# A change to a kernel

A Trainium2 kernel in raw Bass for eight cores. Each change is traced through the code before it is run; then its result is given, and at the end why.

## The inputs

The reference program's inputs, by name, type and shape, before any split over the cores:

~~~text
L0_attn_x: float32 [4, 4096, 2048]
L0_attn_Wq: float32 [2048, 2048]
L0_attn_Wk: float32 [512, 2048]
L0_attn_Wv: float32 [512, 2048]
L0_attn_Wo: float32 [2048, 2048]
L0_attn_lambda_q1: float32 [64]
L0_attn_lambda_k1: float32 [64]
L0_attn_lambda_q2: float32 [64]
L0_attn_lambda_k2: float32 [64]
L0_attn_ln_w: float32 [128]
L0_ffn_shared_w1: float32 [2, 2048, 1408]
L0_ffn_shared_b1: float32 [2, 1408]
L0_ffn_shared_w2: float32 [2, 1408, 2048]
L0_ffn_shared_b2: float32 [2, 2048]
L0_ffn_routed_w1: float32 [16, 2048, 1408]
L0_ffn_routed_b1: float32 [16, 1408]
L0_ffn_routed_w2: float32 [16, 1408, 2048]
L0_ffn_routed_b2: float32 [16, 2048]
L0_ffn_centroids: float32 [16, 2048]
L0_ffn_bias: float32 [16]
~~~

## The kernel

This version passes the check below. Parts that the changes do not touch are left out, as marked.

~~~python
import math
import contextlib
import numpy as np
import ml_dtypes
import concourse.bass as bass
import concourse.mybir as mybir
from concourse.bass_utils import run_bass_kernel_spmd
F32 = mybir.dt.float32
BF16 = mybir.dt.bfloat16
I32 = mybir.dt.int32
AF = mybir.ActivationFunctionType
ALU = mybir.AluOpType
AX = mybir.AxisListType
P = 128
D = 2048
T = 4096
OWN = 2048
DFF = 1408
NRE = 16
NSH = 2
# ... lines 21 to 27 left out
TS = 256
NT = 47
# ... lines 30 to 37 stand in the diff
    xseq = nc.dram_tensor("xseq", [T, D], F32, kind="ExternalInput").ap()
    wqT = nc.dram_tensor("wqT", [D, D], F32, kind="ExternalInput").ap()
    wkT = nc.dram_tensor("wkT", [D, 512], F32, kind="ExternalInput").ap()
# ... lines 41 to 50 left out
    ident_in = nc.dram_tensor("ident", [P, P], BF16, kind="ExternalInput").ap()
# ... lines 52 to 54 left out
    tile_in = nc.dram_tensor("tileno", [P, NT], F32, kind="ExternalInput").ap()
    exp_in = nc.dram_tensor("expno", [P, NRE], F32, kind="ExternalInput").ap()
    row1_in = nc.dram_tensor("row1", [P, FC], F32, kind="ExternalInput").ap()
# ... lines 58 to 75 stand in the diff
    passing = []
    def passing_sem(name):
        passing.append(nc.alloc_semaphore(name=name))
        return passing[-1]
    def glob(name, shape, dt=F32):
        return es.enter_context(nc.sbuf_tensor(name, shape, dt))
    ident = glob("g_ident", [P, P], BF16)
# ... lines 83 to 195 left out
    s_slot0 = sem("slots_zeroed")
    s_acc0 = sem("sums_zeroed")
# ... lines 198 to 286 left out
            def to_fm(n):
                G = n // 2
                for part in range(2):
                    eng.wait_ge(s_tr[part], n + 1)
                    if n % 2 == 1 and G >= 2:
                        eng.wait_ge(s_vmm, 2 * (G - 1))
                    eng.tensor_copy(
                        out=xf4[:, xf_place(n), 8 * part:8 * part + 8, :],
                        in_=psT[part].ap().rearrange("p (c f) -> p c f", f=128),
                    ).then_inc(s_ev[part], 1)
# ... lines 297 to 306 left out
            def transposes(n):
                eng.wait_ge(s_xln, n + 1)
                for part in range(2):
                    if n >= 1:
                        eng.wait_ge(s_ev[part], n)
                    for c in range(8):
                        ins = eng.transpose(
                            out=psT[part][:, c * 128:(c + 1) * 128],
                            in_=xln[:, (8 * part + c) * 128:(8 * part + c + 1) * 128],
                            identity=ident[:])
                    ins.then_inc(s_tr[part], 1)
# ... lines 318 to 395 left out
    s2 = lambda name, shape, dt=F32: es2.enter_context(nc.sbuf_tensor(name, shape, dt))
# ... lines 397 to 400 left out
    qb = [s2(f"p2_q{i}", [P, 512], BF16) for i in range(NQB)]
    pb = [s2(f"p2_p{i}", [P, 1024], BF16) for i in range(4)]
    dif = s2("p2_dif", [P, 1024])
# ... lines 404 to 409 stand in the diff
    lrms = s2("p2_lrms", [P, 8])
    rrms = s2("p2_rrms", [P, 8])
    ysb = s2("p2_ysb", [P, D])
# ... lines 413 to 416 left out
    rsy = s2("p2_rsy", [P, 1])
    S_ps = p2t("p2_s", [P, 2048])
    pv_ps = p2t("p2_pv", [P, 1536])
# ... lines 420 to 425 stand in the diff
    s_msk = sem("masked")
# ... lines 427 to 454 left out
    NU = 64
    first_step = [0]
    first_mask = [0]
    for U in range(NU):
# ... lines 459 to 465 left out
    with nc.Block("ph2") as blk:
# ... lines 467 to 470 left out
        def wo_chunk(U):
            w = U - WO_LAG
# ... lines 473 to 478 stand in the diff
            for U in range(NU):
                upto = PIECES1 + (NPIECE - PIECES1) * first_step[U + 1] // first_step[NU]
                eng.wait_ge(s_exp, first_step[U] + 1)
# ... lines 482 to 492 stand in the diff
                eng.wait_ge(s_qst[i], 16 * 16)
# ... lines 494 to 496 left out
                              in_=q_scr[u, :, g * 512:(g + 1) * 512]).then_inc(s_q[U % NQB], 16)
# ... lines 498 to 508 stand in the diff
                    tile += 1
# ... lines 510 to 512 left out
            while tile < 16:
                eng.wait_ge(s_xm, tile + 1)
                eng.dma_start(out=xmid_scr[tile], in_=xo[:]).then_inc(s_xmw, 16)
# ... lines 516 to 520 left out
        def p2_tensor(eng):
            def scores(U, j):
# ... lines 523 to 528 left out
                for r in range(2):
                    for slot, i0, col in STEPS[U // 16][j][0]:
                        width = 512 - 128 * i0
                        at = (n % 2) * 1024 + r * 512 + col
# ... lines 533 to 560 left out
            def transposes(m):
                eng.wait_ge(s_abf, m + 1)
                if wo_done[0] > 0:
                    eng.wait_ge(s_yev, wo_done[0])
                for b in range(8):
                    ins = eng.transpose(out=sh_ps.ap().bitcast(BF16)[:, b * 128:(b + 1) * 128],
                                        in_=abf[:, b * 128:(b + 1) * 128], identity=ident[:])
                ins.then_inc(s_trp, 1)
                trp_done[0] = m + 1
# ... lines 570 to 689 left out
            def to_fm(m):
                eng.wait_ge(s_trp, m + 1)
                g = m // 8
                if g >= 2 and m % 8 == 0:
                    eng.wait_ge(s_womm, 16 * (g - 1))
                eng.tensor_copy(out=afm[g % 2][:, (m % 8) * 1024:(m % 8 + 1) * 1024],
                                in_=sh_ps.ap().bitcast(BF16)).then_inc(s_afm, 1)
# ... lines 697 to 766 left out
    s3 = lambda name, shape, dt: es3.enter_context(nc.sbuf_tensor(name, shape, dt))
    b1_sb = s3("p3_b1", [P, NEXP * FC], F32)
    b1t = s3("p3_b1t", [P, NT * FC], F32)
    b2_sb = s3("p3_b2", [NEXP, D], BF16)
    gT = s3("p3_gT", [NEXP, OWN], BF16)
# ... lines 772 to 782 stand in the diff
    idx2 = s3("p3_idx2", [P, NT * 4], I32)
    es3r = contextlib.ExitStack()
    sR = lambda name, shape, dt=F32: es3r.enter_context(nc.sbuf_tensor(name, shape, dt))
# ... lines 786 to 788 left out
    gk = sR("r_gk", [P, 64])
    tokno = sR("r_tokno", [P, 16], I32)
# ... lines 791 to 799 left out
    xfr = [sR(f"r_xf{i}", [P, D], BF16) for i in range(2)]
# ... lines 801 to 812 left out
    m01 = sR("r_m01", [P, 256])
    m23 = sR("r_m23", [P, 256])
# ... lines 815 to 822 left out
    sprod = [sR(f"r_sprod{k}", [P, 256]) for k in range(4)]
# ... lines 824 to 829 stand in the diff
    psT = [pR(f"r_psT{i}", [P, 1024], BF16) for i in range(2)]
# ... lines 831 to 845 left out
    s_rev = sem("r_xf_written")
# ... lines 847 to 849 left out
    s_rv = sem("r_vec_steps")
# ... lines 851 to 862 stand in the diff
            eng.memset(onesb[:], 1.0).then_inc(s_rone, 1)
            eng.memset(gT[:], 1.0).then_inc(s_rone, 1)
            eng.dma_start(out=centT_sb.ap().rearrange("p (c e) -> p c e", c=16),
# ... lines 866 to 878 stand in the diff
                    eng.dma_start(out=step8[:], in_=step_in).then_inc(s_rcs, 16)
                    eng.dma_start(out=tileno[:], in_=tile_in).then_inc(s_rcs, 16)
                    eng.dma_start(out=expno[:], in_=exp_in).then_inc(s_rcs, 16)
# ... lines 882 to 884 left out
                    eng.dma_start(out=b1_sb[:], in_=b1all).then_inc(s_rcs, 16)
# ... lines 886 to 899 stand in the diff
                eng.activation(out=lnr[:, n:n + 1], in_=m3sb[:, 2 * n + 1:2 * n + 2],
# ... lines 901 to 914 left out
        def r_tensor(eng):
            eng.wait_ge(s_rcg, 32)
            for n in range(16):
                b2 = n % 2
                eng.wait_ge(s_rx2, n + 1)
                for part in range(2):
                    if n >= 1:
                        eng.wait_ge(s_rev, 2 * n - 1 + part)
                    for c in range(8):
                        ins = eng.transpose(
                            out=psT[part][:, c * 128:(c + 1) * 128],
                            in_=x2bf[n % 4][:, (8 * part + c) * 128:(8 * part + c + 1) * 128],
                            identity=ident[:])
# ... lines 928 to 943 left out
            for n in range(16):
                if n > 0:
                    eng.wait_ge(s_rgT, n)
                eng.transpose(out=gt_ps[:], in_=gall[:, n * 16:(n + 1) * 16],
                              identity=ident[:]).then_inc(s_rgt, 1)
        def r_vector(eng):
            for n in range(16):
# ... lines 951 to 958 left out
                if n >= 1:
                    for part in range(2):
# ... lines 961 to 966 stand in the diff
                eng.wait_ge(s_rrs, n + 1)
# ... lines 968 to 970 left out
                eng.tensor_scalar(out=x2bf[buf][:], in0=xmt[buf][:],
                                  scalar1=m3sb[:, 2 * n:2 * n + 1], scalar2=r3sb[:, n:n + 1],
                                  op0=ALU.subtract, op1=ALU.mult).then_inc(s_rx2, 1)
# ... lines 974 to 979 stand in the diff
            def by_tile(t):
                return t.ap().rearrange("p (i e) -> p i e", e=16)
# ... lines 982 to 991 left out
            eng.tensor_scalar(out=score[:], in0=score[:], scalar1=1.0, scalar2=None,
                              op0=ALU.add).then_inc(s_rv, 1)
# ... lines 994 to 1124 left out
            eng.tensor_tensor(out=idx1.ap().rearrange("p (j c) -> p j c", c=FC),
                              in0=trow1.ap().unsqueeze(2).broadcast_to([P, NT, FC]),
                              in1=row1.ap().unsqueeze(1).broadcast_to([P, NT, FC]),
                              op=ALU.add).then_inc(s_rv, 1)
            eng.tensor_tensor(out=idx2.ap().rearrange("p (j c) -> p j c", c=4),
                              in0=trow2.ap().unsqueeze(2).broadcast_to([P, NT, 4]),
                              in1=row2.ap().unsqueeze(1).broadcast_to([P, NT, 4]),
                              op=ALU.add).then_inc(s_rv, 1)
            for k in range(4):
                eng.tensor_tensor(out=by_tile(gprod[k]), in0=by_tile(sel[k]),
                                  in1=over_e(gk.ap()[:, 16 * k:16 * k + 16]),
                                  op=ALU.mult).then_inc(s_rv, 1)
            n += 6
            eng.wait_ge(s_rv, n)
            eng.tensor_tensor(out=m01[:], in0=gprod[0][:], in1=gprod[1][:],
                              op=ALU.add).then_inc(s_rv, 1)
            eng.tensor_tensor(out=m23[:], in0=gprod[2][:], in1=gprod[3][:],
# ... lines 1142 to 1152 stand in the diff
            for c in range(FC):
                eng.tensor_tensor(out=tprod[c % 2].ap().rearrange("p (j e) -> p j e", e=16),
                                  in0=toh.ap().rearrange("p (j e) -> p j e", e=16),
                                  in1=b1v[:, :, c].unsqueeze(1).broadcast_to([P, NT, 16]),
                                  op=ALU.mult).then_inc(s_rv, 1)
                n += 1
                eng.wait_ge(s_rv, n)
                eng.reduce_sum(out=b1tv[:, :, c],
                               in_=tprod[c % 2].ap().rearrange("p (j e) -> p j e", e=16),
                               axis=AX.X).then_inc(s_rv, 1)
# ... lines 1163 to 1173 left out
    es3r.close()
    es3m = contextlib.ExitStack()
# ... lines 1176 to 1182 stand in the diff
    sost = sM("m_sost", [P, 2 * 512])
    bnz = [sM(f"m_bnz{i}", [P, 24]) for i in range(2)]
    mvz = [sM(f"m_mvz{i}", [P, 2]) for i in range(2)]
    vez = [sM(f"m_vez{i}", [P, 1]) for i in range(2)]
# ... lines 1187 to 1207 stand in the diff
    def last_w2(q):
        if q < 4:
            return w2.ap()[:, q * FC * 512:(q + 1) * FC * 512]
        at = (2 * FC * 512 if q < 6 else 0) + (q % 2) * FC * 512
        return w1.ap()[:, at:at + FC * 512]
    jobs = [("s", 0)] + [("r", j) for j in range(NT)] + [("s", 1)]
    h_at, y_at, w1_at, w2_at = {}, {}, {}, {}
# ... lines 1215 to 1219 left out
        kind, b = job
        h_at[job], y_at[job] = nh, ny
# ... lines 1222 to 1233 left out
    routed_h = h_at["s", 1]
    block_h = routed_h + 4 * FC
# ... lines 1236 to 1248 stand in the diff
    s_w1g = [sem(f"m_w1_gathered{i}") for i in range(FC)]
    s_w2g = [sem(f"m_w2_gathered{i}") for i in range(4)]
    s_h = sem("m_h")
    s_relu = sem("m_relu")
    s_y = sem("m_y")
    s_yevS = sem("m_y_evicted_first")
    s_yevR = sem("m_y_evicted")
    s_sos = [sem(f"m_sums_set{i}") for i in range(2)]
    s_yadd = [sem(f"m_y_added{i}") for i in range(2)]
    s_zlg = sem("m_sum_loaded0")
    s_xlg = sem("m_res_loaded0")
    s_zl = [sem(f"m_sum_loaded{i}") for i in (1, 2)]
    s_xl = [sem(f"m_res_loaded{i}") for i in (1, 2)]
# ... lines 1262 to 1264 left out
    s_mh = sem("m_minus_half")
# ... lines 1266 to 1271 stand in the diff
            last_w1 = eng.alloc_register("last_w1")
            last_row2 = eng.alloc_register("last_w2")
            eng.reg_mov(last_slot, NSLOT - 1)
            eng.reg_mov(last_tok, OWN - 1)
# ... lines 1276 to 1297 stand in the diff
                        eng.wait_ge(s_yadd[0], 16 * j)
                        eng.wait_ge(s_yadd[1], 16 * j)
# ... lines 1300 to 1307 stand in the diff
                job = ("r", j)
                for c in range(FC):
                    s, fills, free = w1_at[job, c]
                    eng.wait_ge(s_h, free)
                    eng.indirect_dma_start(
                        out=w1[:, c * 2048:(c + 1) * 2048], out_offset=None,
                        in_=w1in, in_offset=bass.IndirectOffsetOnAxis(
# ... lines 1315 to 1320 stand in the diff
                        out=w2[:, q * FC * 512:(q + 1) * FC * 512], out_offset=None,
                        in_=w2s, in_offset=bass.IndirectOffsetOnAxis(
# ... lines 1323 to 1330 stand in the diff
                    add_rows(j - 1)
            add_rows(NT - 1)
            for th in range(2):
                eng.wait_ge(s_yadd[th], 16 * NT)
            def load(f):
                if f > 0:
                    eng.wait_ge(s_out[0], 16 * f)
                eng.dma_start(out=xb[0], in_=xmid_scr[f]).then_inc(s_xlg, 16)
                eng.dma_start(out=zb[0], in_=acc_scr[f * P:(f + 1) * P, :]).then_inc(s_zlg, 16)
# ... lines 1340 to 1342 left out
            for n, f in enumerate(finish):
# ... lines 1344 to 1347 left out
                eng.dma_start(out=yout[f * P:(f + 1) * P, :], in_=zb[place[f]]).then_inc(
# ... lines 1349 to 1352 left out
            eng.wait_ge(s_out[0], 128)
            for i in (1, 2):
                eng.wait_ge(s_out[i], 64)
        def m_sync(eng):
            def shared_w1(b, ch):
                s, fills, free = w1_at[("s", b), ch]
                if free:
# ... lines 1360 to 1412 stand in the diff
            for q in (4, 5):
                eng.dma_start(out=last_w2(q), in_=w2_rows(q)).then_inc(s_w2l[q - 4], 16)
# ... lines 1415 to 1417 left out
                shared_w1(1, ch)
# ... lines 1419 to 1438 stand in the diff
                    eng.wait_ge(s_x2T, 32)
                for ch in range(2 * FC):
                    s, fills, free = w1_at[("s", b), ch]
                    eng.wait_ge(s_w1[s], 16 * (fills + 1))
                    for half in range(2):
                        if n >= 2:
                            eng.wait_ge(s_relu, n - 1)
                        for dc in range(16):
# ... lines 1447 to 1459 stand in the diff
                for ch in range(2 * FC):
                    at = ch * 512 + (tt % 4) * 128
                    ins = eng.matmul(
                        out=out, lhsT=hT[tt // 4][:, at:at + 128],
# ... lines 1464 to 1469 stand in the diff
            for dq in range(4):
                for q in range(2 * dq, 2 * dq + 2):
                    s, fills, free = w2_at[("s", 0), q]
                    eng.wait_ge(s_w2[s], 16 * (fills + 1))
                for tt in range(8):
# ... lines 1475 to 1485 stand in the diff
                    eng.wait_ge(s_relu, n - 1)
# ... lines 1487 to 1497 stand in the diff
                        y_bank_free(m)
                        for ch in range(FC):
# ... lines 1500 to 1506 stand in the diff
                        ins.then_inc(s_y, 1)
# ... lines 1508 to 1510 left out
            for tt in range(8):
                for dq in range(4):
                    if tt == 0:
                        for q in range(2 * dq, 2 * dq + 2):
                            if q < 4:
                                s, fills, free = w2_at[("s", 1), q]
                                eng.wait_ge(s_w2[s], 16 * (fills + 1))
# ... lines 1518 to 1521 left out
        def m_scalar(eng):
            def block_relu(b):
                n = h_at["s", b]
                for ch in range(2 * FC):
                    for half in range(2):
                        eng.wait_ge(s_h, n + 1)
                        eng.activation(out=hT[half][:, ch * 512:(ch + 1) * 512],
                                       in_=h_ps[n % 2][:], func=AF.Relu,
                                       bias=b1_sb[:, NRE * FC + ch:NRE * FC + ch + 1]).then_inc(s_relu, 1)
                        n += 1
            block_relu(0)
            for k in range(32):
                tile = k % 8
                eng.wait_ge(s_y, k + 1)
# ... lines 1536 to 1543 stand in the diff
                    eng.wait_ge(s_h, n + 1)
                    eng.activation(out=hTa[:, ch * TS:(ch + 1) * TS],
                                   in_=h_ps[n % 2][:, 0:TS], func=AF.Relu,
# ... lines 1547 to 1577 stand in the diff
            st = 0
            for n, f in enumerate(finish):
# ... lines 1580 to 1582 left out
                eng.wait_ge(s_zlg if f < 8 else s_zl[f % 2], loaded)
                eng.wait_ge(s_xlg if f < 8 else s_xl[f % 2], loaded)
                eng.scalar_tensor_tensor(out=z, in0=x, scalar=r3sb[:, f:f + 1], in1=z,
                                         op0=ALU.mult, op1=ALU.add).then_inc(s_zst, 1)
                st += 1
                eng.wait_ge(s_zst, st)
                for dq in range(4):
# ... lines 1590 to 1596 stand in the diff
                        eng.wait_ge(s_yevR, m - 32)
                    ins = eng.bn_stats(out=bnz[b][:, 6 * dq:6 * dq + 6], in_=zq)
# ... lines 1599 to 1606 left out
                eng.tensor_scalar(out=vez[b][:], in0=mvz[b][:, 1:2], scalar1=EPS, scalar2=None,
                                  op0=ALU.add).then_inc(s_zmv, 1)
                eng.wait_ge(s_zrs, n + 1)
                eng.tensor_scalar(out=z, in0=z, scalar1=mvz[b][:, 0:1], scalar2=rsz[b][:],
                                  op0=ALU.subtract, op1=ALU.mult).then_inc(s_zst, 1)
# ... lines 1612 to 1623 left out
def _host_inputs(inputs):
# ... lines 1625 to 1638 left out
    w2 = np.concatenate([inputs["L0_ffn_routed_w2"], inputs["L0_ffn_shared_w2"]], 0)
# ... lines 1640 to 1647 left out
    d["lnwbc"] = np.ascontiguousarray(
        np.broadcast_to(inputs["L0_attn_ln_w"][None, :], (P, VD))).astype(f32)
# ... lines 1650 to 1658 stand in the diff
    row = np.arange(P, dtype=f32)[:, None]
    d["rev"] = np.broadcast_to(np.arange(NRE, 0, -1, dtype=f32)[None, :], (P, NRE)).copy()
# ... lines 1661 to 1694 left out
~~~

## The check

Each version is built for the chip and then run in the instruction-level simulator with its race detector on. The run must end, and the outputs must be finite and agree with the reference within bounds. A version can fail by a data race, a semaphore race, a deadlock, NaN or inf, wrong values, a read of memory that it has not written, or a refusal by the build. The simulator fills memory that was never written with NaN and refuses most reads of bytes that still belong to an earlier tile.

## Change 1, to the kernel above

~~~diff
--- before.py
+++ after.py
@@ -30,8 +30,6 @@
 NSLOT = NT * TS
 FC = DFF // P
 FAR = 1000000.0
-XW = D // 2
-XP = XW + NRE + 1
 BLK = 1024
 def build_program():
     nc = bass.Bass("TRN2", target_bir_lowering=False)
@@ -58,18 +56,16 @@
     row2_in = nc.dram_tensor("row2", [P, 4], F32, kind="ExternalInput").ap()
     mask_in = nc.dram_tensor("mask", [P, 2 * P], BF16, kind="ExternalInput").ap()
     tok_in = nc.dram_tensor("tokno", [P, 16], I32, kind="ExternalInput").ap()
-    zrows = nc.dram_tensor("zrows", [TS, XP], I32, kind="ExternalInput").ap()
-    zacc = nc.dram_tensor("zacc", [P, D], F32, kind="ExternalInput").ap()
+    slots_in = nc.dram_tensor("noslots", [P, 4 * NT], I32, kind="ExternalInput").ap()
     yout = nc.dram_tensor("yout", [OWN, D], F32, kind="ExternalOutput").ap()
     q_scr = nc.dram_tensor("q_scr", [NPAIR, P, OWN], BF16, kind="Internal").ap()
     xmid_scr = nc.dram_tensor("xmid_scr", [16, P, D], F32, kind="Internal").ap()
     w1s = nc.dram_tensor("w1s", [NSH * FC * P, 2048], BF16, kind="Internal").ap()
     w2s = nc.dram_tensor("w2s", [NEXP * 4 * P, FC * 512], BF16, kind="Internal").ap()
-    x2_scr = nc.dram_tensor("x2_scr", [OWN, XP], I32, kind="Internal").ap()
-    xs_scr = nc.dram_tensor("xs_scr", [NSLOT, XP], I32, kind="Internal").ap()
+    x2_scr = nc.dram_tensor("x2_scr", [OWN, D], BF16, kind="Internal").ap()
+    x2t_scr = nc.dram_tensor("x2t_scr", [8, P, D], BF16, kind="Internal").ap()
+    slot_scr = nc.dram_tensor("slot_scr", [NSLOT, 2], I32, kind="Internal").ap()
     acc_scr = nc.dram_tensor("acc_scr", [OWN, D], F32, kind="Internal").ap()
-    x2_rows = x2_scr.bitcast(BF16)[:, 0:D]
-    xs_rows = xs_scr.bitcast(BF16)[:, 0:D]
     es = contextlib.ExitStack()
     def sem(name):
         return es.enter_context(nc.semaphore(name))
@@ -404,6 +400,7 @@
     junk = s2("p2_junk", [P, 1024], BF16)
     abf = s2("p2_abf", [P, 1024], BF16)
     mask = s2("p2_mask", [P, 256], BF16)
+    zero = s2("p2_zero", [P, 1024])
     rden = s2("p2_rden", [P, 8])
     rneg = s2("p2_rneg", [P, 8])
     ssq = s2("p2_ssq", [P, 8])
@@ -420,6 +417,7 @@
     sh_ps = p2t("p2_sh", [P, 512])
     s_wo = sem("wo_weights")
     s_mask = sem("mask_loaded")
+    s_zero = sem("zeros")
     s_q = [sem(f"q_loaded{i}") for i in range(NQB)]
     s_qk = sem("scores")
     s_exp = sem("exps")
@@ -473,6 +471,8 @@
             return w if w >= 0 else None
         def p2_gpsimd(eng):
             nc.clear_and_free_semaphores(passing)
+            eng.memset(zero[:], 0.0).then_inc(s_zero, 1)
+            eng.wait_ge(s_exp, 1)
             eng.dma_start(out=wo_sb.ap().rearrange("p (c f) -> p c f", c=16),
                           in_=woT.rearrange("(c p) f -> p c f", p=P)).then_inc(s_wo, 16)
             n = PIECES1
@@ -482,11 +482,6 @@
                 while n < upto:
                     cast_piece(eng, n)
                     n += 1
-                for j in range(NT * U // NU, NT * (U + 1) // NU):
-                    eng.dma_start(out=xs_scr[j * TS:(j + 1) * TS, :], in_=zrows).then_inc(s_slot0, 16)
-                if U < 8:
-                    eng.dma_start(out=acc_scr[BLK + U * P:BLK + (U + 1) * P, :],
-                                  in_=zacc).then_inc(s_acc0, 16)
         def p2_sync(eng):
             eng.dma_start(out=mask[:], in_=mask_in).then_inc(s_mask, 16)
             for i in range(4):
@@ -498,11 +493,22 @@
             for U in range(NQB):
                 load_q(U)
             eng.dma_start(out=xo[:], in_=xseq[0:P, :]).then_inc(s_xo, 16)
+            eng.dma_start(out=slot_scr.rearrange("(p n) w -> p (n w)", p=P),
+                          in_=slots_in).then_inc(s_slot0, 16)
             tile = 0
             for U in range(NU):
                 if U + NQB < NU:
                     eng.wait_ge(s_qk, first_step[U + 1])
                     load_q(U + NQB)
+                if U == 0:
+                    eng.wait_ge(s_zero, 1)
+                if U % 4 == 0:
+                    for half in range(2):
+                        i = BLK // P + U // 8
+                        eng.dma_start(
+                            out=acc_scr[i * P + U % 8 * 16:i * P + U % 8 * 16 + 64,
+                                        half * 1024:(half + 1) * 1024],
+                            in_=zero[0:64, :]).then_inc(s_acc0, 16)
                 if U >= WO_LAG + 5 and (U - WO_LAG - 5) % 4 == 0:
                     eng.wait_ge(s_xm, tile + 1)
                     eng.dma_start(out=xmid_scr[tile], in_=xo[:]).then_inc(s_xmw, 16)
@@ -772,11 +778,8 @@
     nmr = s3("p3_nmr", [P, 16], F32)
     m3sb = s3("p3_m3", [P, 32], F32)
     r3sb = s3("p3_r3", [P, 16], F32)
-    texp = s3("p3_texp", [P, NT], F32)
-    expno = s3("p3_expno", [P, NRE], F32)
-    pay = s3("p3_pay", [P, 16 * (NRE + 1)], I32)
-    gate_t = s3("p3_gate", [P, 2 * NT], F32)
-    tok_t = s3("p3_tok", [P, 2 * NT], I32)
+    pay = s3("p3_pay", [P, 128], I32)
+    tab = s3("p3_tab", [P, 4 * NT], I32)
     x2T = s3("p3_x2T", [P, 16 * BLK], BF16)
     sidx = s3("p3_sidx", [P, 64], I32)
     idx1 = s3("p3_idx1", [P, NT * FC], I32)
@@ -824,6 +827,8 @@
     past = sR("r_past", [P, NT * 16])
     again = sR("r_again", [P, NT])
     toh = sR("r_toh", [P, NT * 16])
+    texp = sR("r_texp", [P, NT])
+    expno = sR("r_expno", [P, NRE])
     trow1 = sR("r_trow1", [P, NT])
     trow2 = sR("r_trow2", [P, NT])
     tprod = [sR(f"r_tprod{i}", [P, NT * 16]) for i in range(2)]
@@ -851,12 +856,12 @@
     s_rpk = sem("r_picked")
     s_rcum = sem("r_counts")
     s_rgat = sem("r_gates")
-    s_rpay = sem("r_gates_stored")
+    s_rx2t = [sem(f"r_transposed_stored{i}") for i in range(2)]
     s_rgt = sem("r_gate_transposed")
     s_rgT = sem("r_gT_written")
     def transposed(n):
         if n < 8:
-            return x2T.ap().rearrange("p (c t) -> p c t", c=16)[:, :, n * P:(n + 1) * P]
+            return x2T.ap().rearrange("p (s c t) -> p s c t", s=8, c=16)[:, n]
         return xfr[n % 2].ap().rearrange("p (c t) -> p c t", c=16)
     with nc.Block("ph3r") as blk:
         def r_gpsimd(eng):
@@ -866,13 +871,18 @@
                           in_=centT.rearrange("(c p) e -> p c e", p=P)).then_inc(s_rcg, 16)
             eng.dma_start(out=b2_sb[:], in_=b2all).then_inc(s_rcg, 16)
         def r_sync(eng):
+            def store_transposed(n):
+                eng.wait_ge(s_rev, 2 * n + 2)
+                eng.dma_start(out=x2t_scr[n - 8], in_=xfr[n % 2][:]).then_inc(s_rx2t[n % 2], 16)
             for n in range(16):
                 if n >= 4:
                     eng.wait_ge(s_rx2, n - 3)
                 eng.dma_start(out=xmt[n % 4][:], in_=xmid_scr[n]).then_inc(s_rxm[n % 4], 16)
                 if n >= 4:
-                    eng.dma_start(out=x2_rows[(n - 4) * P:(n - 3) * P, :],
+                    eng.dma_start(out=x2_scr[(n - 4) * P:(n - 3) * P, :],
                                   in_=x2bf[n % 4][:]).then_inc(s_rx2s[n % 4], 16)
+                if n >= 10:
+                    store_transposed(n - 2)
                 if n == 3:
                     eng.dma_start(out=bias_sb[:], in_=biasbc).then_inc(s_rcs, 16)
                     eng.dma_start(out=rev[:], in_=rev_in).then_inc(s_rcs, 16)
@@ -886,14 +896,14 @@
                     eng.dma_start(out=tokno[:], in_=tok_in).then_inc(s_rcs, 16)
             for n in range(12, 16):
                 eng.wait_ge(s_rx2, n + 1)
-                eng.dma_start(out=x2_rows[n * P:(n + 1) * P, :],
+                eng.dma_start(out=x2_scr[n * P:(n + 1) * P, :],
                               in_=x2bf[n % 4][:]).then_inc(s_rx2s[n % 4], 16)
-            eng.wait_ge(s_rgat, 1)
-            eng.dma_start(out=x2_scr.rearrange("(i p) w -> p i w", p=P)[:, :, XW:XP],
-                          in_=pay.ap().rearrange("p (i w) -> p i w", i=16)).then_inc(s_rpay, 16)
+            for n in range(14, 16):
+                store_transposed(n)
             for i in range(4):
                 eng.wait_ge(s_rx2s[i], 64)
-            eng.wait_ge(s_rpay, 16)
+            for i in range(2):
+                eng.wait_ge(s_rx2t[i], 64)
         def r_scalar(eng):
             for n in range(16):
                 eng.wait_ge(s_rst, n + 1)
@@ -961,6 +971,8 @@
                         eng.wait_ge(s_rtr, 2 * (n - 1) + part + 1)
                         if n >= 3:
                             eng.wait_ge(s_rlg, n - 2)
+                        if n >= 11:
+                            eng.wait_ge(s_rx2t[(n - 1) % 2], 16 * ((n - 9) // 2))
                         eng.tensor_copy(
                             out=transposed(n - 1)[:, 8 * part:8 * part + 8, :],
                             in_=psT[part].ap().rearrange("p (c t) -> p c t", c=8)).then_inc(s_rev, 1)
@@ -974,6 +986,7 @@
             for part in range(2):
                 eng.wait_ge(s_rtr, 31 + part)
                 eng.wait_ge(s_rlg, 14)
+                eng.wait_ge(s_rx2t[1], 48)
                 eng.tensor_copy(
                     out=transposed(15)[:, 8 * part:8 * part + 8, :],
                     in_=psT[part].ap().rearrange("p (c t) -> p c t", c=8)).then_inc(s_rev, 1)
@@ -1142,11 +1155,11 @@
                               op=ALU.add).then_inc(s_rv, 1)
             n += 2
             eng.wait_ge(s_rv, n)
-            eng.tensor_copy(out=pay.ap().rearrange("p (i w) -> p i w", i=16)[:, :, NRE],
-                            in_=tokno[:])
-            eng.tensor_tensor(
-                out=pay.ap().bitcast(F32).rearrange("p (i w) -> p i w", i=16)[:, :, 0:NRE],
-                in0=by_tile(m01), in1=by_tile(m23), op=ALU.add)
+            pay3 = pay.ap().rearrange("p (k i w) -> p k i w", k=4, w=2)
+            eng.tensor_copy(out=pay3[:, :, :, 1],
+                            in_=tokno.ap().unsqueeze(1).broadcast_to([P, 4, 16]))
+            eng.tensor_copy(out=pay.ap().bitcast(F32).rearrange("p (n w) -> p n w", w=2)[:, :, 0],
+                            in_=gk[:])
             eng.tensor_tensor(out=gall[:], in0=m01[:], in1=m23[:], op=ALU.add).then_inc(s_rgat, 1)
             b1v = b1_sb.ap()[:, 0:NRE * FC].rearrange("p (e c) -> p e c", c=FC)
             b1tv = b1t.ap().rearrange("p (j c) -> p j c", c=FC)
@@ -1176,7 +1189,7 @@
     sM = lambda name, shape, dt=F32: es3m.enter_context(nc.sbuf_tensor(name, shape, dt))
     pM = lambda name, shape, dt=F32: es3m.enter_context(nc.psum_tensor(name, shape, dt))
     regB = sM("m_regB", [P, 3 * 16 * TS], BF16)
-    regC = sM("m_regC", [P, 4 * XP])
+    regC = sM("m_regC", [P, 2 * D])
     w1 = sM("m_w1", [P, FC * 2048], BF16)
     w2 = sM("m_w2", [P, 4 * FC * 512], BF16)
     hTa = sM("m_hT", [P, 2 * FC * 512], BF16)
@@ -1187,21 +1200,27 @@
     rsz = [sM(f"m_rsz{i}", [P, 1]) for i in range(2)]
     mhalf = sM("m_mhalf", [P, 1])
     h_ps = [pM(f"m_h{i}", [P, 512]) for i in range(2)]
-    y_ps = [pM(f"m_y{i}", [P, 512]) for i in range(4)]
+    YB = 4
+    y_ps = [pM(f"m_y{i}", [P, 512]) for i in range(YB)]
+    t_ps = [pM(f"m_t{i}", [P, 1024], BF16) for i in range(2)]
     hT = [hTa.ap(), regB.ap()[:, 0:2 * FC * 512]]
-    x3 = x2T.ap().rearrange("p (c t) -> p c t", c=16)
+    x4 = x2T.ap().rearrange("p (s c t) -> p s c t", s=8, c=16)
     def tile_x(j):
-        if j < 3:
-            return x2T.ap()[:, j * 16 * TS:(j + 1) * 16 * TS]
-        return regB.ap()[:, (j % 3) * 16 * TS:(j % 3 + 1) * 16 * TS]
-    ysb = [regC.ap()[:, i * D:(i + 1) * D] for i in range(2)]
-    xrow = [regC.ap().bitcast(I32)[:, i * XP:(i + 1) * XP] for i in range(4)]
-    TABW = 2 * NT * (NRE + 1)
-    tab = regC.ap()[:, 0:TABW].rearrange("p (n w) -> p n w", n=2 * NT)
-    tabprod = regC.ap()[:, TABW:TABW + 2 * NT * NRE].rearrange("p (n e) -> p n e", e=NRE)
-    tabexp = regC.ap()[:, TABW + 2 * NT * NRE:TABW + 3 * NT * NRE].rearrange(
-        "p (j e) -> p j e", e=NRE)
+        at = x2T.ap()[:, 0:16 * TS] if j == 0 else regB.ap()[:, (j % 2) * 16 * TS:(j % 2 + 1) * 16 * TS]
+        return at.rearrange("p (c t) -> p c t", c=16)
+    def tile_rows(j, th):
+        if j == 0:
+            return regC.ap().bitcast(BF16)[:, th * D:(th + 1) * D]
+        return regB.ap()[:, 32 * TS + th * D:32 * TS + (th + 1) * D]
+    gate_of = tab.ap().bitcast(F32)
     x2f = x2T.ap().bitcast(F32)
+    ysb = [regC.ap()[:, i * D:(i + 1) * D] for i in range(2)] + [
+        x2f[:, i * D:(i + 1) * D] for i in range(4)]
+    def y_pair(j):
+        return 0 if j >= NT - 2 else j % 3
+    y_before = [max([i for i in range(j) if y_pair(i) == y_pair(j)], default=None)
+                for j in range(NT)]
+    y_last = max(j for j in range(NT) if y_pair(j) > 0)
     zb = [ysb[0], x2f[:, 0:D], x2f[:, 2 * D:3 * D]]
     xb = [ysb[1], x2f[:, D:2 * D], x2f[:, 3 * D:4 * D]]
     W1RING = 5
@@ -1236,13 +1255,13 @@
     finish = [0, 1, 2, 3, 4, 8, 5, 9, 10, 6, 11, 12, 7, 13, 14, 15]
     place = {f: 0 if f < 8 else 1 + f % 2 for f in finish}
     use = {f: f if f < 8 else (f - 8) // 2 for f in finish}
-    s_xrl = [sem(f"m_row_loaded{i}") for i in range(4)]
-    s_sct = [sem(f"m_row_scattered{i}") for i in range(4)]
+    s_sct = sem("m_slots_scattered")
     s_tab = sem("m_table_loaded")
-    s_tprod = sem("m_table_gates")
-    s_gate = sem("m_slot_gates")
+    s_rows0 = sem("m_rows_filled")
+    s_xg = [sem(f"m_rows_gathered{i}") for i in range(2)]
+    s_xtr = sem("m_rows_transposed")
+    s_xT = sem("m_tile_written")
     s_x2T = sem("m_block_loaded")
-    s_xT = [sem(f"m_tile_loaded{i}") for i in range(3)]
     s_w1 = [sem(f"m_w1_loaded{i}") for i in range(FC)]
     s_w2 = [sem(f"m_w2_loaded{i}") for i in range(4)]
     s_w2l = [sem(f"m_w2_last{i}") for i in range(4)]
@@ -1266,6 +1285,15 @@
     s_zo = sem("m_out_ready")
     s_out = [sem(f"m_out_stored{i}") for i in range(3)]
     with nc.Block("ph3m") as blk:
+        def w2_rows(q):
+            row = ((NRE + q % 2) * 4 + q // 2) * P
+            return w2s[row:row + P, :]
+        def load_w2(eng, b, q):
+            s, fills, free = w2_at[("s", b), q]
+            if free:
+                eng.wait_ge(s_y, free)
+            eng.dma_start(out=w2[:, s * FC * 512:(s + 1) * FC * 512],
+                          in_=w2_rows(q)).then_inc(s_w2[s], 16)
         def m_gpsimd(eng):
             last_slot = eng.alloc_register("last_slot")
             last_tok = eng.alloc_register("last_tok")
@@ -1276,22 +1304,29 @@
             eng.reg_mov(last_w1, NRE * FC * P - 1)
             eng.reg_mov(last_row2, NRE * 4 * P - 1)
             eng.memset(mhalf[:], -0.5).then_inc(s_mh, 1)
-            eng.wait_ge(s_slot0, 16 * NT)
-            for i in range(2):
-                eng.dma_start(out=xrow[i], in_=x2_scr[i * P:(i + 1) * P, :]).then_inc(s_xrl[i], 16)
-            for i in range(16):
-                eng.wait_ge(s_xrl[i % 4], 16 * (i // 4 + 1))
-                for k in range(4):
-                    eng.indirect_dma_start(
-                        out=xs_scr, out_offset=bass.IndirectOffsetOnAxis(
-                            ap=sidx[:, 16 * k + i:16 * k + i + 1], axis=0),
-                        in_=xrow[i % 4], in_offset=None,
-                        bounds_check=last_slot, oob_is_err=False).then_inc(s_sct[i % 4], 16)
-                if i + 2 < 16:
-                    if i >= 2:
-                        eng.wait_ge(s_sct[(i + 2) % 4], 64 * ((i + 2) // 4))
-                    eng.dma_start(out=xrow[(i + 2) % 4],
-                                  in_=x2_scr[(i + 2) * P:(i + 3) * P, :]).then_inc(s_xrl[(i + 2) % 4], 16)
+            eng.wait_ge(s_slot0, 16)
+            for n in range(64):
+                eng.indirect_dma_start(
+                    out=slot_scr, out_offset=bass.IndirectOffsetOnAxis(ap=sidx[:, n:n + 1], axis=0),
+                    in_=pay[:, 2 * n:2 * n + 2], in_offset=None,
+                    bounds_check=last_slot, oob_is_err=False).then_inc(s_sct, 16)
+            eng.memset(tile_rows(0, 0), 0.0)
+            eng.memset(tile_rows(0, 1), 0.0)
+            eng.memset(regB[:, 2 * FC * 512:48 * TS], 0.0).then_inc(s_rows0, 1)
+            def gather_rows(j, th):
+                if j == 1:
+                    eng.wait_ge(s_y, y_at["r", 0])
+                elif j > 1:
+                    eng.wait_ge(s_xtr, 4 * (j - 1) + 2 * th + 2)
+                eng.indirect_dma_start(
+                    out=tile_rows(j, th), out_offset=None,
+                    in_=x2_scr, in_offset=bass.IndirectOffsetOnAxis(
+                        ap=tab[:, 4 * j + 2 * th + 1:4 * j + 2 * th + 2], axis=0),
+                    bounds_check=last_tok, oob_is_err=False).then_inc(s_xg[th], 16)
+            eng.wait_ge(s_tab, 16)
+            eng.wait_ge(s_rows0, 1)
+            for th in range(2):
+                gather_rows(0, th)
             def add_rows(j):
                 for th in range(2):
                     if j > 0:
@@ -1300,8 +1335,8 @@
                     eng.wait_ge(s_yevR, 8 * j + 7 + th)
                     eng.indirect_dma_start(
                         out=acc_scr, out_offset=bass.IndirectOffsetOnAxis(
-                            ap=tok_t[:, 2 * j + th:2 * j + th + 1], axis=0),
-                        in_=ysb[th], in_offset=None, bounds_check=last_tok, oob_is_err=False,
+                            ap=tab[:, 4 * j + 2 * th + 1:4 * j + 2 * th + 2], axis=0),
+                        in_=ysb[2 * y_pair(j) + th], in_offset=None, bounds_check=last_tok, oob_is_err=False,
                         compute_op=ALU.add).then_inc(s_yadd[th], 16)
             eng.wait_ge(s_cast, 16 * 4 * NRE)
             for j in range(NT):
@@ -1315,6 +1350,8 @@
                             ap=idx1[:, j * FC + c:j * FC + c + 1], axis=0),
                         bounds_check=last_w1, oob_is_err=False).then_inc(s_w1g[s], 16)
                 for q in range(4):
+                    if q % 2 == 0 and j + 1 < NT:
+                        gather_rows(j + 1, q // 2)
                     s, fills, free = w2_at[job, q]
                     eng.wait_ge(s_y, free)
                     eng.indirect_dma_start(
@@ -1323,8 +1360,7 @@
                             ap=idx2[:, j * 4 + q:j * 4 + q + 1], axis=0),
                         bounds_check=last_row2, oob_is_err=False).then_inc(s_w2g[s], 16)
                 if j == 1:
-                    eng.wait_ge(s_acc0, 128)
-                    eng.wait_ge(s_gate, 1)
+                    eng.wait_ge(s_acc0, 16 * 32)
                     for i in range(2):
                         eng.wait_ge(s_sos[i], 16 * 16)
                 if j > 0:
@@ -1360,53 +1396,24 @@
                     eng.wait_ge(s_h, free)
                 eng.dma_start(out=w1[:, s * 2048:(s + 1) * 2048],
                               in_=w1s[ch * P:(ch + 1) * P, :]).then_inc(s_w1[s], 16)
-            def w2_rows(q):
-                row = ((NRE + q % 2) * 4 + q // 2) * P
-                return w2s[row:row + P, :]
             def shared_w2(b, q):
-                s, fills, free = w2_at[("s", b), q]
-                if free:
-                    eng.wait_ge(s_y, free)
-                eng.dma_start(out=w2[:, s * FC * 512:(s + 1) * FC * 512],
-                              in_=w2_rows(q)).then_inc(s_w2[s], 16)
-            def routed_tokens(j):
-                if j >= 3:
-                    eng.wait_ge(s_y, y_at["r", 0])
-                if j >= 6:
-                    eng.wait_ge(s_h, h_at["r", j - 3] + FC)
-                eng.dma_start_transpose(
-                    out=tile_x(j).rearrange("p (c f) -> p c f", f=TS),
-                    in_=xs_rows[j * TS:(j + 1) * TS, :]).then_inc(s_xT[j % 3], 16)
+                load_w2(eng, b, q)
             eng.wait_ge(s_castS, 16 * 6 * NSH)
             for ch in range(FC):
                 shared_w1(0, ch)
             for q in range(4):
                 shared_w2(0, q)
+            eng.wait_ge(s_sct, 16 * 64)
+            eng.dma_start(out=tab.ap().rearrange("p (n w) -> p n w", w=2),
+                          in_=slot_scr.rearrange("(n p) w -> p n w", p=P)).then_inc(s_tab, 16)
             for ch in range(FC, 2 * FC):
                 shared_w1(0, ch)
-            for i in range(4):
-                eng.wait_ge(s_sct[i], 256)
-            eng.dma_start(out=tab.bitcast(I32), in_=xs_scr.rearrange(
-                "(n p) w -> p n w", p=P)[:, :, XW:XP]).then_inc(s_tab, 16)
-            eng.wait_ge(s_h, h_at["r", 0])
-            for j in range(3):
-                routed_tokens(j)
-            for dq in range(4):
-                for tt in range(8):
-                    n = 8 * dq + tt
-                    eng.wait_ge(s_yevS, n + 1)
-                    eng.dma_start(
-                        out=acc_scr[tt * P:(tt + 1) * P, dq * 512:(dq + 1) * 512],
-                        in_=sost[:, (n % 2) * 512:(n % 2 + 1) * 512]).then_inc(s_sos[n % 2], 16)
-                if dq < 2:
-                    shared_w2(0, 4 + 2 * dq)
-                    shared_w2(0, 5 + 2 * dq)
-            for j in range(3, NT):
-                routed_tokens(j)
-                if j in (6, 7):
-                    eng.dma_start_transpose(
-                        out=x3[:, :, (j - 6) * 512:(j - 5) * 512],
-                        in_=x2_rows[BLK + (j - 6) * 512:BLK + (j - 5) * 512, :]).then_inc(s_x2T, 16)
+            for th in range(2):
+                eng.wait_ge(s_yadd[th], 16 * (y_last + 1))
+            for i in range(2):
+                eng.dma_start(out=x4[:, 4 * i:4 * i + 4].rearrange("p s c t -> p s (c t)"),
+                              in_=x2t_scr[4 * i:4 * i + 4].rearrange("s p f -> p s f"),
+                              ).then_inc(s_x2T, 16)
             for ch in range(W1RING):
                 shared_w1(1, ch)
             eng.wait_ge(s_h, routed_h)
@@ -1419,20 +1426,12 @@
             eng.wait_ge(s_h, block_h)
             for q in (6, 7):
                 eng.dma_start(out=last_w2(q), in_=w2_rows(q)).then_inc(s_w2l[q - 4], 16)
-            for th in range(2):
-                eng.wait_ge(s_yadd[th], 16 * NT)
-            for f in range(8, 16):
-                i = f % 2
-                if f >= 10:
-                    eng.wait_ge(s_out[1 + i], 16 * use[f])
-                eng.dma_start(out=zb[1 + i], in_=acc_scr[f * P:(f + 1) * P, :]).then_inc(s_zl[i], 16)
-                eng.dma_start(out=xb[1 + i], in_=xmid_scr[f]).then_inc(s_xl[i], 16)
         def m_tensor(eng):
             def y_bank_free(m):
-                if m >= 4 and m - 4 < 32:
-                    eng.wait_ge(s_yevS, m - 3)
-                elif m >= 4:
-                    eng.wait_ge(s_yevR, m - 3 - 32)
+                if m >= YB and m - YB < 32:
+                    eng.wait_ge(s_yevS, m - YB + 1)
+                elif m >= YB:
+                    eng.wait_ge(s_yevR, m - YB + 1 - 32)
             def block_h_chunks(b):
                 n = h_at["s", b]
                 if b == 1:
@@ -1447,13 +1446,13 @@
                             ins = eng.matmul(
                                 out=h_ps[n % 2][:],
                                 lhsT=w1[:, s * 2048 + dc * 128:s * 2048 + (dc + 1) * 128],
-                                rhs=x3[:, dc, half * 512:(half + 1) * 512],
+                                rhs=x4[:, 4 * half:4 * half + 4, dc, :],
                                 start=(dc == 0), stop=(dc == 15))
                         ins.then_inc(s_h, 1)
                         n += 1
             def block_y(b, tt, dq, m, w2_of):
                 y_bank_free(m)
-                out = y_ps[m % 4][:]
+                out = y_ps[m % YB][:]
                 tok = b * BLK + tt * 128
                 eng.matmul(out=out, lhsT=gT[:, tok:tok + 128],
                            rhs=b2_sb[:, dq * 512:(dq + 1) * 512], start=True, stop=False)
@@ -1464,6 +1463,17 @@
                         rhs=w2_of(2 * dq + ch // FC)[:, (ch % FC) * 512:(ch % FC + 1) * 512],
                         start=False, stop=(ch == 2 * FC - 1))
                 ins.then_inc(s_y, 1)
+            def transposes(j, th):
+                eng.wait_ge(s_xg[th], 16 * (j + 1))
+                for part in range(2):
+                    n = 4 * j + 2 * th + part
+                    if n >= 2:
+                        eng.wait_ge(s_xT, n - 1)
+                    for c in range(8):
+                        at = (8 * part + c) * 128
+                        ins = eng.transpose(out=t_ps[part][:, c * 128:(c + 1) * 128],
+                                            in_=tile_rows(j, th)[:, at:at + 128], identity=ident[:])
+                    ins.then_inc(s_xtr, 1)
             block_h_chunks(0)
             eng.wait_ge(s_relu, h_at["r", 0])
             m = 0
@@ -1475,11 +1485,13 @@
                     block_y(0, tt, dq, m, lambda q: w2.ap()[
                         :, (q % 4) * FC * 512:(q % 4 + 1) * FC * 512])
                     m += 1
+                if dq >= 2:
+                    transposes(0, dq - 2)
             for j in range(NT):
                 job = ("r", j)
                 n = h_at[job]
                 xs = tile_x(j)
-                eng.wait_ge(s_xT[j % 3], 16 * (j // 3 + 1))
+                eng.wait_ge(s_xT, 4 * j + 4)
                 for ch in range(FC):
                     s, fills, free = w1_at[job, ch]
                     eng.wait_ge(s_w1g[s], 16 * (fills + 1))
@@ -1487,11 +1499,13 @@
                     for dc in range(16):
                         ins = eng.matmul(out=h_ps[n % 2][:, 0:TS],
                                          lhsT=w1[:, s * 2048 + dc * 128:s * 2048 + (dc + 1) * 128],
-                                         rhs=xs[:, dc * TS:(dc + 1) * TS],
+                                         rhs=xs[:, dc, :],
                                          start=(dc == 0), stop=(dc == 15))
                     ins.then_inc(s_h, 1)
                     n += 1
                 for dq in range(4):
+                    if dq % 2 == 0 and j + 1 < NT:
+                        transposes(j + 1, dq // 2)
                     s, fills, free = w2_at[job, dq]
                     eng.wait_ge(s_w2g[s], 16 * (fills + 1))
                     for th in range(2):
@@ -1500,7 +1514,7 @@
                             if dq == 0 and th == 0:
                                 eng.wait_ge(s_relu, h_at[job] + ch + 1)
                             ins = eng.matmul(
-                                out=y_ps[m % 4][:],
+                                out=y_ps[m % YB][:],
                                 lhsT=hTa[:, ch * TS + th * 128:ch * TS + (th + 1) * 128],
                                 rhs=w2[:, (s * FC + ch) * 512:(s * FC + ch + 1) * 512],
                                 start=(ch == 0), stop=(ch == FC - 1))
@@ -1536,8 +1550,15 @@
                 if k >= 2:
                     eng.wait_ge(s_sos[k % 2], 16 * (k // 2))
                 eng.activation(out=sost[:, (k % 2) * 512:(k % 2 + 1) * 512],
-                               in_=y_ps[k % 4][:], func=AF.Identity,
+                               in_=y_ps[k % YB][:], func=AF.Identity,
                                bias=nmr[:, tile:tile + 1]).then_inc(s_yevS, 1)
+                eng.wait_ge(s_yevS, k + 1)
+                eng.dma_start(
+                    out=acc_scr[tile * P:(tile + 1) * P, k // 8 * 512:(k // 8 + 1) * 512],
+                    in_=sost[:, (k % 2) * 512:(k % 2 + 1) * 512]).then_inc(s_sos[k % 2], 16)
+                if k in (7, 15):
+                    load_w2(eng, 0, 4 + k // 8 * 2)
+                    load_w2(eng, 0, 5 + k // 8 * 2)
             for j in range(NT):
                 n = h_at["r", j]
                 for ch in range(FC):
@@ -1547,31 +1568,35 @@
                                    bias=b1t[:, j * FC + ch:j * FC + ch + 1]).then_inc(s_relu, 1)
                     n += 1
             block_relu(1)
+            for th in range(2):
+                eng.wait_ge(s_yadd[th], 16 * NT)
+            for f in range(8, 16):
+                i = f % 2
+                if f >= 10:
+                    eng.wait_ge(s_out[1 + i], 16 * use[f])
+                eng.dma_start(out=zb[1 + i], in_=acc_scr[f * P:(f + 1) * P, :]).then_inc(s_zl[i], 16)
+                eng.dma_start(out=xb[1 + i], in_=xmid_scr[f]).then_inc(s_xl[i], 16)
         def m_vector(eng):
-            eng.wait_ge(s_tab, 16)
-            eng.tensor_tensor(out=tabexp, in0=texp.ap().unsqueeze(2).broadcast_to([P, NT, NRE]),
-                              in1=expno.ap().unsqueeze(1).broadcast_to([P, NT, NRE]),
-                              op=ALU.is_equal).then_inc(s_tprod, 1)
-            eng.wait_ge(s_tprod, 1)
-            eng.tensor_tensor(
-                out=tabprod.rearrange("p (j t) e -> p j t e", t=2),
-                in0=tab[:, :, 0:NRE].rearrange("p (j t) e -> p j t e", t=2),
-                in1=tabexp.unsqueeze(2).broadcast_to([P, NT, 2, NRE]),
-                op=ALU.mult).then_inc(s_tprod, 1)
-            eng.tensor_copy(out=tok_t[:], in_=tab.bitcast(I32)[:, :, NRE])
-            eng.wait_ge(s_tprod, 2)
-            eng.reduce_sum(out=gate_t[:], in_=tabprod, axis=AX.X).then_inc(s_gate, 1)
-            eng.wait_ge(s_gate, 1)
+            def to_fm(j, th):
+                for part in range(2):
+                    eng.wait_ge(s_xtr, 4 * j + 2 * th + part + 1)
+                    eng.tensor_copy(
+                        out=tile_x(j)[:, 8 * part:8 * part + 8, th * 128:(th + 1) * 128],
+                        in_=t_ps[part].ap().rearrange("p (c t) -> p c t", c=8)).then_inc(s_xT, 1)
+            for th in range(2):
+                to_fm(0, th)
             for j in range(NT):
                 m = y_at["r", j]
                 for dq in range(4):
+                    if dq % 2 == 0 and j + 1 < NT:
+                        to_fm(j + 1, dq // 2)
                     for th in range(2):
                         eng.wait_ge(s_y, m + 1)
-                        if dq == 0 and j > 0:
-                            eng.wait_ge(s_yadd[th], 16 * j)
-                        eng.tensor_scalar(out=ysb[th][:, dq * 512:(dq + 1) * 512],
-                                          in0=y_ps[m % 4][:],
-                                          scalar1=gate_t[:, 2 * j + th:2 * j + th + 1],
+                        if dq == 0 and y_before[j] is not None:
+                            eng.wait_ge(s_yadd[th], 16 * (y_before[j] + 1))
+                        eng.tensor_scalar(out=ysb[2 * y_pair(j) + th][:, dq * 512:(dq + 1) * 512],
+                                          in0=y_ps[m % YB][:],
+                                          scalar1=gate_of[:, 4 * j + 2 * th:4 * j + 2 * th + 1],
                                           scalar2=None, op0=ALU.mult).then_inc(s_yevR, 1)
                         m += 1
             m = y_at["s", 1]
@@ -1590,7 +1615,7 @@
                     zq = z[:, dq * 512:(dq + 1) * 512]
                     if f >= 8:
                         eng.wait_ge(s_y, m + 1)
-                        eng.scalar_tensor_tensor(out=zq, in0=y_ps[m % 4][:],
+                        eng.scalar_tensor_tensor(out=zq, in0=y_ps[m % YB][:],
                                                  scalar=nmr[:, f:f + 1], in1=zq, op0=ALU.add,
                                                  op1=ALU.add).then_inc(s_yevR, 1)
                         m += 1
@@ -1650,9 +1675,8 @@
     d["lamvec"] = np.concatenate(
         [inputs["L0_attn_lambda_q1"], inputs["L0_attn_lambda_k1"],
          inputs["L0_attn_lambda_q2"], inputs["L0_attn_lambda_k2"]]).reshape(1, 256).astype(f32)
-    d["zrows"] = np.zeros((TS, XP), dtype=np.int32)
-    d["zrows"][:, XP - 1] = int(FAR)
-    d["zacc"] = np.zeros((P, D), dtype=f32)
+    d["noslots"] = np.zeros((P, 4 * NT), dtype=np.int32)
+    d["noslots"][:, 1::2] = int(FAR)
     d["tokno"] = (np.arange(P)[:, None] + P * np.arange(16)[None, :]).astype(np.int32)
     d["ident"] = np.eye(P, dtype=bf16)
     d["upper"] = np.triu(np.ones((P, P), f32), 1).astype(bf16)
~~~

### Trace

1. Hunks in order.
 - Constants XW and XP go.
 - DRAM: `zrows`, `zacc`, `xs_scr` go; `noslots`, `x2t_scr`, `slot_scr` come.
 - Phase 2: `zero` [P,1024], `s_zero`; zero and slot DMAs move to sync.
 - Phase 3 tiles: `pay` [P,128], `tab` [P,188]; `texp`, `expno` move to the router scope.
 - Router: `s_rx2t` and `store_transposed`, x2T laid out (s c t), `pay` rebuilt.
 - Last phase, tiles: regC [P,2D], `t_ps` (2 banks), `tile_x`, `tile_rows`, three ysb pairs.
 - Last phase, semaphores: `s_sct`, `s_rows0`, `s_xg`, `s_xtr`, `s_xT`.
 - gpsimd scatters slots and gathers rows, PE transposes, vector evicts; scalar stores sums and loads some w2 and the final tiles; sync reloads x2T.
 - Host inputs match.

2. Zeroing of `acc_scr`. `if U % 4 == 0` gives U = 0, 4, ..., 60. Row start is `i * P + U % 8 * 16`, with i = 8 + U//8: U=0 covers rows 1024..1087, U=4 covers 1088..1151, U=60 covers 1984..2047. Two halves each make 32 DMAs, and `eng.wait_ge(s_acc0, 16 * 32)` agrees. `s_zero` is waited on at U=0 before the first read.

3. Does phase 3 reuse `zero` while those DMAs still read it? No printed phase 2 line waits on `s_acc0`. The later `xmid_scr[tile]` stores go out on the same sync queue, also from SBUF. The Trainium skill (DMA page) says that within one queue of one SDMA engine a later completed descriptor means that an earlier one has finished reading, though not writing. 64 and 128 partitions both spread over 16 engines. A completed wait on the last `s_xmw` would therefore cover these reads; that wait would lie in lines 516 to 520, left out. The matter remains an open risk.

4. Router stores. `store_transposed(n)` waits `s_rev >= 2n+2`. The copy of tile n-1 waits `s_rx2t[(n-1)%2] >= 16*((n-9)//2)`. n=11: tile 10 overwrites tile 8's xfr, value 16. n=12: tile 11 over tile 9, value 16. n=15: tile 14 over tile 12, value 48 (8, 10, 12). Tile 15 waits 48 on parity 1 (9, 11, 13). Final values are 64 each. Sync at iteration n waits for the copy of tile n-2, which vector makes in iteration n-1, whose xmt load went out earlier. No cycle.

5. `pay`. Index (k i w) puts token and gate of n = 16k+i at columns 2n+1 and 2n. The scatter uses `sidx[:, n:n + 1]` with `pay[:, 2 * n:2 * n + 2]`, and `gk` is laid out 16k+i, so they agree. Integer copies below 2048 are exact. `tab` is loaded after `s_sct >= 1024`; columns 4j+2th and 4j+2th+1 match gate and token. Unused slots carry gate 0 and token 1000000, skipped by bounds.

6. Stale rows. `tile_rows(0, th)` is zeroed over bf16 columns 0..4095 of regC. Later rows use regB 8192..12287: hT[1] writes 0..11263 and the memset covers 11264..12287. All bytes are finite before the first read, and gate 0 removes skipped rows.

7. Overlaps. `tile_x(0)` is x2T 0..4095, written after PE transposes that follow every PE read of block 0. ysb[2] covers the same bytes and is first written at j=1, after h of tile 0. `tile_x(j+1)` replaces tile j-1's buffer, and transposes(j+1) follow h(j) in PE order. ysb[0] covers regC's tile 0 rows, written after transposes(0). `y_last` = 44, so x2T is reloaded after adds 0..44; tiles 45 and 46 use pair 0. PSUM is 2 + 4 + 2 = 8 banks.

8. Queues for deadlock. Scalar's `load_w2` at k=7 and 15 follows `s_y` 8 and 16. transposes wait `s_xT >= n-1`, fed by vector in the same order. Sync loads `tab` after slots are scattered, and gpsimd scatters first. No cycle is found.

9. Row gather semaphores. PE: `eng.wait_ge(s_xg[th], 16 * (j + 1))`. gpsimd for j > 1: `eng.wait_ge(s_xtr, 4 * (j - 1) + 2 * th + 2)`. For tile 2, th 1, this is 4+2+2 = 8, so PE has passed its wait on gather (1,1) before gather (2,1) is issued. Tile 46 gives 184, likewise ordered.

10. The exception is j == 1: `eng.wait_ge(s_y, y_at["r", 0])`, which is 32. Is PE past its tile 0 waits by then? In the block loop `if dq >= 2: transposes(0, dq - 2)` stands after the tt loop. With dq=2, transposes(0,0) follows the 24th `s_y` increment, so its wait on `s_xg[0]` precedes the 32nd. With dq=3, transposes(0,1) follows the 32nd increment. So `s_y` = 32 is reached before PE executes `wait_ge(s_xg[1], 16)`.

11. Does anything else hold gather (1,1)? gpsimd at j=0 issues eleven w1 gathers whose `free` values concern slots last used by block 0's h chunks, then gather (1,0), w2 q=0 and q=1 (slots released by block 0's y), then gather (1,1). `add_rows` starts at j > 0. None of these printed waits depends on `s_xtr` or `s_xg[1]`. gpsimd itself never waits on `s_xg`.

12. Consequence: gathers (0,1) and (1,1) both add 16 to `s_xg[1]`, and both can be in flight while PE waits for 16. The skill's DMA page says that two in-flight DMAs sharing one semaphore can meet a wait with the later one's early engine completions, and that writes on one queue are not ordered. So the wait for 16 can be met by a mixture of increments. In time, gather (0,1) was issued long before, so the numbers would likely be right; the order is missing all the same.

13. Remaining places: the f >= 8 loads moved to scalar wait `s_yadd` 16*47 after block_relu(1), so x2T has been read. `rhs=x4[:, 4 * half:4 * half + 4, dc, :]` is 4×128 = 512 columns, one bank.

14. Weighing: step 12 is a semaphore wait with no ordering between two increments, independent of hidden lines. Step 3 is a possible data race depending on left-out lines and partly covered by queue read order. The forecast is a semaphore race on `s_xg[1]`; a data race on `zero` is the second candidate.

Verdict before the run: it fails with a semaphore race (chance of passing: 25 in 100).

### Result

The version failed with a semaphore race.

~~~text
SemaphoreRace: Pool (I-28065) increments semaphore 179:m_rows_gathered1 from 16 to 32 and is not ordered after PE (I-31762)'s wait for it >= 16, which can be met by Pool (I-28034) (incremented it to 16) and also by this update: on hardware the wait may pass after either.
~~~

## Trying a fix

Steps 10 to 12 found it: Pool I-28065 is gather (1,1), I-28034 gather (0,1), and PE I-31762 the wait in `transposes(0, 1)`. The j == 1 branch needs its `s_y` wait for `hT[1]`, and also the `s_xtr` wait that later tiles have.

~~~diff
--- before.py
+++ after.py
@@ -1317,5 +1317,5 @@
                 if j == 1:
                     eng.wait_ge(s_y, y_at["r", 0])
-                elif j > 1:
+                if j > 0:
                     eng.wait_ge(s_xtr, 4 * (j - 1) + 2 * th + 2)
                 eng.indirect_dma_start(
~~~

Gather (1,1) now waits for `s_xtr` 4, which PE reaches only after its wait on `s_xg[1]`; gather (1,0) waits for 2. Those transposes need only the tile 0 gathers, already issued, and vector's copies, so no cycle appears. The `s_yadd` increments are chained by Pool's own waits. The run already reached the last phase, which speaks against a race on `zero`. A later hidden fault remains the main risk. Chance of passing: 84 in 100.

The patched version passed the check.

The run confirms that the missing order on `s_xg[1]` is supplied and that nothing the check looks for lay behind it; the patched version was not run on a chip. The patch cures the fault. Gather (1,1) gives up starting before `transposes(0, 1)` is complete. For gather (1,0) the added wait for 2 brings no new order, because `s_y` at 32 already implies it. The kept `s_y` wait still guards hT[1] for that gather.

## Why change 1 failed

The rule, from the check's message and the Trainium skill's DMA page: a wait on a count is unsafe when a later DMA may add to the same semaphore, unless that increment is ordered after the wait or after the increments that the wait counted. Pool waits on neither here.

The row gathers and their semaphores are new with the change, and no earlier line orders gather (1,1) after PE's wait for 16. For gather (1,1) the `s_y` wait protects only the bytes of hT[1]; for gather (1,0) it also places the increment after PE's wait on `s_xg[0]`.

A chip can be harmed: the page says that two in-flight DMAs sharing a semaphore can fill a count before the first has landed. Stale rows here: not run.

The trace in hindsight. The forecast was right. Step 10 decided it, placing `transposes(0,1)` after the 32nd `s_y` increment; step 12 then named `s_xg[1]`, the semaphore in the message. Two remarks were too broad. Step 7's "replaces tile j-1's buffer" holds only from j = 2 on, because tile 0 lies in x2T and `tile_x(2)` in regB. Step 14's "independent of hidden lines" overlooks the `free` values of step 11.

Recounted: 8 for tile 2 and 184 for tile 46 in step 9, 24 and 32 in step 10, `y_last` 44, 32 zeroing DMAs.

Step 11 rested partly on the left-out `free` values; the message confirms that nothing orders the increment. Step 12's "likely be right" about the numbers is a guess that no run shows.

Step 3's doubt about `zero` rested on left-out lines. The patched version has the same lines and passed, so the check does not object to them; the chip is not settled by that.

To carry over. When a change gathers successive tiles on one DMA semaphore, check for the first tiles too that the next gather is held by something the consumer does after its wait on the previous one, or by the previous gather's own completion. A count from earlier work on that engine, such as `s_y` at 32 here, does not show that the wait has passed.
